# Deferring the attention key-buffer initialisation and the border-key padding on the scalar engine into the first window-attention trip, with the zero fill of the value buffers split on the vector engine

A Trainium2 kernel in raw Bass, reviewed for correctness before it was run.

## The reference

~~~python
import numpy as np
import jax
import jax.numpy as jnp
def _softmax(x, axis=-1):
    return jax.nn.softmax(x, axis=axis)
def _gelu(x):
    return jax.nn.gelu(x, approximate=True)
def _silu(x):
    return jax.nn.silu(x)
def _sigmoid(x):
    return jax.nn.sigmoid(x)
def _layernorm(x, axis=-1, eps=1e-05):
    m = jnp.mean(x, axis=axis, keepdims=True)
    v = jnp.var(x, axis=axis, keepdims=True)
    return (x - m) / jnp.sqrt(v + eps)
def _scatter_add(tgt, idx, src, axis=0):
    return tgt.at[idx].add(src)
def _segment_sum(src, seg, n):
    return jax.ops.segment_sum(src, seg, n)
kernel_name = 'mk_conv_attn_hybrid_d2_conv_nhwc768_r4_42ea50'
def setup_inputs(seed: int=0):
    np.random.seed(seed)
    _w = jnp.asarray
    def _rec_inputs():
        import jax
        import jax.numpy as jnp
        _gk = jax.random.key(seed)
        x = -0.0002221 + 1 * jax.random.normal(jax.random.fold_in(_gk, 1), (8, 16, 16, 192), jnp.float32)
        return x
    x = _rec_inputs()
    def _L0_conv_setup():
        import jax, jax.numpy as jnp
        import numpy as np
        B, H, W, DIM = (8, 16, 16, 192)
        NH = 12
        HD = DIM // NH
        WS = 14
        N = WS * WS
        MLP = 4 * DIM
        EPS = 1e-05
        def layernorm(x, w, b):
            mu = jnp.mean(x, axis=-1, keepdims=True)
            var = jnp.var(x, axis=-1, keepdims=True)
            return (x - mu) * jax.lax.rsqrt(var + EPS) * w + b
        def window_partition(x, ws):
            b, h, w, c = x.shape
            pad_h = (ws - h % ws) % ws
            pad_w = (ws - w % ws) % ws
            x = jnp.pad(x, ((0, 0), (0, pad_h), (0, pad_w), (0, 0)))
            hp, wp = (h + pad_h, w + pad_w)
            x = x.reshape(b, hp // ws, ws, wp // ws, ws, c)
            windows = x.transpose(0, 1, 3, 2, 4, 5).reshape(-1, ws, ws, c)
            return (windows, (hp, wp))
        def window_unpartition(windows, ws, pad_hw, hw):
            hp, wp = pad_hw
            h, w = hw
            b = windows.shape[0] // (hp * wp // ws // ws)
            x = windows.reshape(b, hp // ws, wp // ws, ws, ws, -1)
            x = x.transpose(0, 1, 3, 2, 4, 5).reshape(b, hp, wp, -1)
            return x[:, :h, :w, :]
        key = jax.random.key(seed)
        ks = jax.random.split(key, 8)
        f = lambda k, shape: jax.random.normal(k, shape, jnp.float32) * 0.02
        return {'x': jax.random.normal(ks[0], (B, H, W, DIM), jnp.float32), 'n1_w': jnp.ones((DIM,), jnp.float32), 'n1_b': jnp.zeros((DIM,), jnp.float32), 'qkv_w': f(ks[1], (DIM, 3 * DIM)), 'qkv_b': jnp.zeros((3 * DIM,), jnp.float32), 'proj_w': f(ks[2], (DIM, DIM)), 'proj_b': jnp.zeros((DIM,), jnp.float32), 'rel_pos_h': f(ks[3], (2 * WS - 1, HD)), 'rel_pos_w': f(ks[4], (2 * WS - 1, HD)), 'n2_w': jnp.ones((DIM,), jnp.float32), 'n2_b': jnp.zeros((DIM,), jnp.float32), 'lin1_w': f(ks[5], (DIM, MLP)), 'lin1_b': jnp.zeros((MLP,), jnp.float32), 'lin2_w': f(ks[6], (MLP, DIM)), 'lin2_b': jnp.zeros((DIM,), jnp.float32)}
    _L0_conv_all = _L0_conv_setup()
    _L0_conv_in = {k: v for k, v in _L0_conv_all.items() if k in ('n1_w', 'n1_b', 'qkv_w', 'qkv_b', 'proj_w', 'proj_b', 'rel_pos_h', 'rel_pos_w', 'n2_w', 'n2_b', 'lin1_w', 'lin1_b', 'lin2_w', 'lin2_b')}
    del _L0_conv_all
    def _L1_attn_setup():
        import math
        import jax, jax.numpy as jnp
        import numpy as np
        EMBED_DIM = 192
        NUM_HEADS = 3
        HEAD_DIM = EMBED_DIM // NUM_HEADS
        key = jax.random.key(seed)
        k1, k2, k3 = jax.random.split(key, 3)
        B, S, D = (4, 512, EMBED_DIM)
        inputs = jax.random.normal(k1, (B, S, D), dtype=jnp.float32)
        W_qkv = jax.random.normal(k2, (D, NUM_HEADS * D), dtype=jnp.float32) * (1.0 / math.sqrt(D))
        b_qkv = jnp.zeros((NUM_HEADS * D,), dtype=jnp.float32)
        W_out = jax.random.normal(k3, (D, D), dtype=jnp.float32) * (1.0 / math.sqrt(D))
        b_out = jnp.zeros((D,), dtype=jnp.float32)
        return {'inputs': inputs, 'W_qkv': W_qkv, 'b_qkv': b_qkv, 'W_out': W_out, 'b_out': b_out}
    _L1_attn_all = _L1_attn_setup()
    _L1_attn_in = {k: v for k, v in _L1_attn_all.items() if k in ('W_qkv', 'b_qkv', 'W_out', 'b_out')}
    del _L1_attn_all
    def _L1_ffn_setup():
        import jax, jax.numpy as jnp
        import numpy as np
        key = jax.random.key(seed)
        ks = jax.random.split(key, 6)
        B, N, D, E, S, H = (4, 1024, 192, 4, 256, 768)
        sc = lambda d: 1.0 / np.sqrt(d)
        return {'x': jax.random.normal(ks[0], (B, N, D), dtype=jnp.float32), 'phi': jax.random.normal(ks[1], (E, S, D), dtype=jnp.float32) * sc(D), 'w1': jax.random.normal(ks[2], (E, D, H), dtype=jnp.float32) * sc(D), 'b1': jnp.zeros((E, H), dtype=jnp.float32), 'w2': jax.random.normal(ks[3], (E, H, D), dtype=jnp.float32) * sc(H), 'b2': jnp.zeros((E, D), dtype=jnp.float32)}
    _L1_ffn_all = _L1_ffn_setup()
    _L1_ffn_in = {k: v for k, v in _L1_ffn_all.items() if k in ('phi', 'w1', 'b1', 'w2', 'b2')}
    del _L1_ffn_all
    return {'x': x, 'L0_conv_n1_w': _L0_conv_in['n1_w'], 'L0_conv_n1_b': _L0_conv_in['n1_b'], 'L0_conv_qkv_w': _L0_conv_in['qkv_w'], 'L0_conv_qkv_b': _L0_conv_in['qkv_b'], 'L0_conv_proj_w': _L0_conv_in['proj_w'], 'L0_conv_proj_b': _L0_conv_in['proj_b'], 'L0_conv_rel_pos_h': _L0_conv_in['rel_pos_h'], 'L0_conv_rel_pos_w': _L0_conv_in['rel_pos_w'], 'L0_conv_n2_w': _L0_conv_in['n2_w'], 'L0_conv_n2_b': _L0_conv_in['n2_b'], 'L0_conv_lin1_w': _L0_conv_in['lin1_w'], 'L0_conv_lin1_b': _L0_conv_in['lin1_b'], 'L0_conv_lin2_w': _L0_conv_in['lin2_w'], 'L0_conv_lin2_b': _L0_conv_in['lin2_b'], 'L1_attn_W_qkv': _L1_attn_in['W_qkv'], 'L1_attn_b_qkv': _L1_attn_in['b_qkv'], 'L1_attn_W_out': _L1_attn_in['W_out'], 'L1_attn_b_out': _L1_attn_in['b_out'], 'L1_ffn_phi': _L1_ffn_in['phi'], 'L1_ffn_w1': _L1_ffn_in['w1'], 'L1_ffn_b1': _L1_ffn_in['b1'], 'L1_ffn_w2': _L1_ffn_in['w2'], 'L1_ffn_b2': _L1_ffn_in['b2']}
def reference(x, L0_conv_n1_w, L0_conv_n1_b, L0_conv_qkv_w, L0_conv_qkv_b, L0_conv_proj_w, L0_conv_proj_b, L0_conv_rel_pos_h, L0_conv_rel_pos_w, L0_conv_n2_w, L0_conv_n2_b, L0_conv_lin1_w, L0_conv_lin1_b, L0_conv_lin2_w, L0_conv_lin2_b, L1_attn_W_qkv, L1_attn_b_qkv, L1_attn_W_out, L1_attn_b_out, L1_ffn_phi, L1_ffn_w1, L1_ffn_b1, L1_ffn_w2, L1_ffn_b2):
    import jax
    import jax.numpy as jnp
    def _L0_conv_ref(x, n1_w, n1_b, qkv_w, qkv_b, proj_w, proj_b, rel_pos_h, rel_pos_w, n2_w, n2_b, lin1_w, lin1_b, lin2_w, lin2_b):
        import jax, jax.numpy as jnp
        import numpy as np
        B, H, W, DIM = (8, 16, 16, 192)
        NH = 12
        HD = DIM // NH
        WS = 14
        N = WS * WS
        MLP = 4 * DIM
        EPS = 1e-05
        def layernorm(x, w, b):
            mu = jnp.mean(x, axis=-1, keepdims=True)
            var = jnp.var(x, axis=-1, keepdims=True)
            return (x - mu) * jax.lax.rsqrt(var + EPS) * w + b
        def window_partition(x, ws):
            b, h, w, c = x.shape
            pad_h = (ws - h % ws) % ws
            pad_w = (ws - w % ws) % ws
            x = jnp.pad(x, ((0, 0), (0, pad_h), (0, pad_w), (0, 0)))
            hp, wp = (h + pad_h, w + pad_w)
            x = x.reshape(b, hp // ws, ws, wp // ws, ws, c)
            windows = x.transpose(0, 1, 3, 2, 4, 5).reshape(-1, ws, ws, c)
            return (windows, (hp, wp))
        def window_unpartition(windows, ws, pad_hw, hw):
            hp, wp = pad_hw
            h, w = hw
            b = windows.shape[0] // (hp * wp // ws // ws)
            x = windows.reshape(b, hp // ws, wp // ws, ws, ws, -1)
            x = x.transpose(0, 1, 3, 2, 4, 5).reshape(b, hp, wp, -1)
            return x[:, :h, :w, :]
        shortcut = x
        h = layernorm(x, n1_w, n1_b)
        win, pad_hw = window_partition(h, WS)
        bw = win.shape[0]
        qkv = win.reshape(bw, N, DIM) @ qkv_w + qkv_b
        qkv = qkv.reshape(bw, N, 3, NH, HD).transpose(2, 0, 3, 1, 4)
        qkv = qkv.reshape(3, bw * NH, N, HD)
        q, k, v = (qkv[0], qkv[1], qkv[2])
        scale = HD ** (-0.5)
        attn = jnp.einsum('bqc,bkc->bqk', q * scale, k)
        coords = jnp.arange(WS)[:, None] - jnp.arange(WS)[None, :] + (WS - 1)
        Rh = rel_pos_h[coords]
        Rw = rel_pos_w[coords]
        r_q = q.reshape(-1, WS, WS, HD)
        rel_h = jnp.einsum('bhwc,hkc->bhwk', r_q, Rh)
        rel_w = jnp.einsum('bhwc,wkc->bhwk', r_q, Rw)
        attn = (attn.reshape(-1, WS, WS, WS, WS) + rel_h[:, :, :, :, None] + rel_w[:, :, :, None, :]).reshape(-1, N, N)
        attn = jax.nn.softmax(attn, axis=-1)
        out = jnp.einsum('bqk,bkc->bqc', attn, v)
        out = out.reshape(bw, NH, WS, WS, HD).transpose(0, 2, 3, 1, 4)
        out = out.reshape(bw, WS, WS, DIM) @ proj_w + proj_b
        out = window_unpartition(out, WS, pad_hw, (H, W))
        x = shortcut + out
        h2 = layernorm(x, n2_w, n2_b)
        mlp = jax.nn.gelu(h2 @ lin1_w + lin1_b, approximate=False) @ lin2_w + lin2_b
        return x + mlp
    def _L1_attn_ref(inputs, W_qkv, b_qkv, W_out, b_out):
        import math
        import jax, jax.numpy as jnp
        import numpy as np
        EMBED_DIM = 192
        NUM_HEADS = 3
        HEAD_DIM = EMBED_DIM // NUM_HEADS
        B, S, D = inputs.shape
        qkv = inputs @ W_qkv + b_qkv
        q, k, v = jnp.split(qkv, 3, axis=2)
        def split_heads(x):
            return x.reshape(B, S, NUM_HEADS, HEAD_DIM).transpose(0, 2, 1, 3)
        q, k, v = (split_heads(q), split_heads(k), split_heads(v))
        scale = 1.0 / math.sqrt(HEAD_DIM)
        attn = jnp.einsum('bhsd,bhtd->bhst', q, k) * scale
        causal = jnp.tril(jnp.ones((S, S), dtype=bool))
        attn = jnp.where(causal[None, None], attn, -jnp.inf)
        attn = jax.nn.softmax(attn, axis=-1)
        out = jnp.einsum('bhst,bhtd->bhsd', attn, v)
        out = out.transpose(0, 2, 1, 3).reshape(B, S, D)
        return out @ W_out + b_out
    def _L1_ffn_ref(x, phi, w1, b1, w2, b2):
        import jax, jax.numpy as jnp
        import numpy as np
        logits = jnp.einsum('bnd,esd->bnes', x, phi)
        B, N, E, S = logits.shape
        dispatch = jax.nn.softmax(logits, axis=1)
        combine = jax.nn.softmax(logits.reshape(B, N, E * S), axis=-1).reshape(B, N, E, S)
        slots = jnp.einsum('bnd,bnes->besd', x, dispatch)
        h = jax.nn.gelu(jnp.einsum('besd,edh->besh', slots, w1) + b1[None, :, None, :])
        y = jnp.einsum('besh,ehd->besd', h, w2) + b2[None, :, None, :]
        out = jnp.einsum('besd,bnes->bnd', y, combine)
        return out
    def _gn(v, G=32, eps=1e-05):
        B_, H_, W_, C_ = v.shape
        g = v.reshape(B_, H_, W_, G, C_ // G)
        m = jnp.mean(g, axis=(1, 2, 4), keepdims=True)
        s = jnp.var(g, axis=(1, 2, 4), keepdims=True)
        return ((g - m) / jnp.sqrt(s + eps)).reshape(v.shape)
    def _ln_c(v, eps=1e-06):
        m = jnp.mean(v, axis=-1, keepdims=True)
        s = jnp.var(v, axis=-1, keepdims=True)
        return (v - m) / jnp.sqrt(s + eps)
    def _ln_t(v, eps=1e-05):
        m = jnp.mean(v, axis=-1, keepdims=True)
        s = jnp.var(v, axis=-1, keepdims=True)
        return (v - m) / jnp.sqrt(s + eps)
    def _to_tokens(v):
        B_, H_, W_, C_ = v.shape
        return v.reshape(B_, H_ * W_, C_)
    def _from_tokens(t, like):
        return t.reshape(like.shape)
    x = _L0_conv_ref(x, L0_conv_n1_w, L0_conv_n1_b, L0_conv_qkv_w, L0_conv_qkv_b, L0_conv_proj_w, L0_conv_proj_b, L0_conv_rel_pos_h, L0_conv_rel_pos_w, L0_conv_n2_w, L0_conv_n2_b, L0_conv_lin1_w, L0_conv_lin1_b, L0_conv_lin2_w, L0_conv_lin2_b)
    t = _to_tokens(x)
    t = t + _L1_attn_ref(_ln_t(t), L1_attn_W_qkv, L1_attn_b_qkv, L1_attn_W_out, L1_attn_b_out)
    t = t + _L1_ffn_ref(_ln_t(t), L1_ffn_phi, L1_ffn_w1, L1_ffn_b1, L1_ffn_w2, L1_ffn_b2)
    x = _from_tokens(t, x)
    return x
_drawn_inputs = setup_inputs
def setup_inputs(seed=0):
    import zlib
    import numpy as np
    out = dict(_drawn_inputs(seed))
    spreads = {'L0_conv_n1_w': (1.0, 0.6),
     'L0_conv_n1_b': (0.0, 0.8),
     'L0_conv_qkv_b': (0.0, 0.1),
     'L0_conv_proj_b': (0.0, 0.1),
     'L0_conv_n2_w': (1.0, 0.6),
     'L0_conv_n2_b': (0.0, 0.76),
     'L0_conv_lin1_b': (0.0, 0.1),
     'L0_conv_lin2_b': (0.0, 0.1),
     'L1_attn_b_qkv': (0.0, 0.1),
     'L1_attn_b_out': (0.0, 0.1),
     'L1_ffn_b1': (0.0, 0.1),
     'L1_ffn_b2': (0.0, 0.1)}
    factors = {'L0_conv_qkv_w': 5.37, 'L0_conv_rel_pos_h': 8.0, 'L0_conv_rel_pos_w': 8.0}
    for name, (base, spread) in spreads.items():
        noise = np.random.default_rng([zlib.crc32(name.encode()), seed]).standard_normal(out[name].shape)
        drawn = base * np.exp(spread * noise) if base else spread * noise
        out[name] = jnp.asarray(drawn.astype(out[name].dtype))
    for name, factor in factors.items():
        out[name] = (out[name] * factor).astype(out[name].dtype)
    return out
~~~

## The kernel before

This version passed the check below.

Parts that the change does not touch are left out, as marked.

~~~python
from contextlib import ExitStack
import concourse.bass as bass
from concourse import mybir
P = 128
F32 = mybir.dt.float32
F32R = mybir.dt.float32r
BF16 = mybir.dt.bfloat16
ALU = mybir.AluOpType
ACT = mybir.ActivationFunctionType
AX = mybir.AxisListType
B, H, W, D = 8, 16, 16, 192
T = H * W
TT = T // P
PAIRS = B // 2
NT = 2 * TT
N = NT * P
R1 = D - P
MLP = 4 * D
MC = MLP // P
WS, NH, HD = 14, 12, 16
G, HG = 3, 4
HP = NH // 2
HALF = WS // 2
QT = HALF * WS
QR = HALF * W
EW = W - WS
EREAL = 2 * H * EW
EPAD = WS * WS - EW * EW
EKEYS = EREAL + EPAD
UH = 2
MAIN = 2 * NH // UH
UNITS = MAIN + NH // UH
OUTS = UNITS // 2
V_BANKS = 7, 6, 5
REL_BANKS = (2, 4, 5, 1), (7, 3, 6, 0)
AH, AD = 3, 64
NE, NS = 4, 256
ST = NE * NS // P
CQ, CK, CV = 0, G * P, 2 * G * P
CL1 = CV + D
CA = CL1 + MLP
CAV = CA + 3 * P
CPHI = CA + 3 * D
CW1 = CPHI + NE * NS
WALL = CW1 + NE * MLP
CHUNK = 256
N1, CQB, CKB, N2, L1B = (2 * G + n for n in (0, 4, 6, 8, 12))
E1B = L1B + MC
NCHUNK = WALL // CHUNK
QKV_CHUNKS = -(-CL1 // CHUNK)
QKV = QKV_CHUNKS * CHUNK
A_CHUNKS = CW1 // CHUNK
L2ROW = 96
VB = 7 * HD
EPS = 1e-5
NEG = -1.0e30
def build(nc, x, xe, wall0, wall1, rel, wp, w2a, w2e, bias_cols, bias_rows, b2r, c_ident, c_keys,
          c_border, c_mask, out):
    with ExitStack() as ctx:
        def sb(name, shape, dt=F32):
            return ctx.enter_context(nc.sbuf_tensor(name, shape, dt))
        def sem(name):
            return ctx.enter_context(nc.semaphore(name))
        xres = sb("xres", [P, B * TT, D])
        ws = sb("ws", [P, 4, CW1], F32R)
        with nc.sbuf_tensor("room", [P, 4 * (WALL - CW1)], F32) as room:
# ... lines 67 to 83 left out
        AREA = 16640
        area = sb("area", [P, AREA])
        ps = ctx.enter_context(nc.psum_tensor("ps", [P, 8, 512], F32))
# ... lines 87 to 117 left out
        CAT = MC * N + MC * D
        (_, cqk, cq2, cv, _, cp, cpt, co) = views([
            (CAT,), (2, 2, N), (2, 2, N), (2 * NT, AH, AD + 1), (376,), (2, 3 * P), (2, 3 * P), (NT, D)])
        CU = 2 * AH
        CUNITS = PAIRS * CU
# ... lines 123 to 162 left out
        mm = nc.tensor.matmul
        def product(out_, wcols, xcols, weights_moving=False):
            x0, x1, x2 = xcols
            c0, c1 = wcols
# ... lines 167 to 174 left out
        def scols(a, b):
            return [s[:, a:b] for s in slots]
        def loop(eng, body):
            with eng.Fori(0, PAIRS - 1) as it:
                body(it, True)
# ... lines 180 to 194 left out
        def gated(eng, n):
            eng.sem_inc(gate[n], 1)
        def position_terms(copy, cols, q):
            got = ps[:, REL_BANKS[cols][q], 0:384]
            got = got.rearrange("p (a y k) -> p a y k", k=4, a=2 * G) if cols else \
# ... lines 200 to 208 left out
        def _(sp):
            sp.dma_start(xres[:, 0:NT, :], x[0:N].rearrange("(t p) d -> p t d", p=P)).then_inc(ld_x, 16)
            sp.dma_start(xedge, xe[0]).then_inc(ld_x, 16)
            for k, wall in enumerate((wall0, wall1)):
                sp.dma_start(first[:, k], wall[:, 0:QKV]).then_inc(ld_q, 16)
            for dst, src in ((ident[:], c_ident), (bcol[:], bias_cols), (brow[:], bias_rows), (kc, c_keys),
                             (kec, c_border), (pt[:, 0, 0, 0:P], c_mask)):
                sp.dma_start(dst, src).then_inc(ld_c, 16)
            sp.wait_ge(setup_pool, 3)
            for r in range(HG):
                q = slice(32 * r, 32 * r + 32)
                sp.dma_start(relt[q, :, q], rel[q]).then_inc(ld_p, 16)
            sp.dma_start(xres[:, NT:, :], x[N:].rearrange("(t p) d -> p t d", p=P)).then_inc(ld_r, 16)
# ... lines 222 to 236 left out
        def _(pool):
# ... lines 238 to 243 left out
            def norm_scale(f, tiles, k):
# ... lines 245 to 249 left out
                nc.gpsimd.tensor_tensor(rstd[:, 0:tiles], rstd[:, 0:tiles], mhalf[:, 0:tiles], ALU.pow)\
                    .then_inc(ln_rstd, 1)
            def split_chunk(c, k, experts=False, final=False):
                pool.wait_ge(ld_w, (c - QKV_CHUNKS) * 32 + 32)
                gated(pool, 2)
# ... lines 255 to 266 left out
                if final:
                    return
                cols2 = bass.ds((c + 1) * CHUNK, CHUNK)
                pool.dma_start(stage[:, 0, :], wall0[:, cols2]).then_inc(ld_w, 16)
                pool.dma_start(stage[:, 1, :], wall1[:, cols2]).then_inc(ld_w, 16)
            norm_scale(0, NT + 1, 1)
            pool.dma_start(stage[:, 0, :], wall0[:, QKV:QKV + CHUNK]).then_inc(ld_w, 16)
            pool.dma_start(stage[:, 1, :], wall1[:, QKV:QKV + CHUNK]).then_inc(ld_w, 16)
            k0 = 1
            rest = A_CHUNKS - QKV_CHUNKS
            per = rest // (PAIRS - 1)
            assert per * (PAIRS - 1) == rest
            def body(it, nxt, chunks):
                n = 4 * per + 1
                base = it * n + k0
                pool.wait_ge(ln_split, it + 1)
                pool.wait_ge(a_v, 1 + it * 3)
                gated(pool, 2)
                for k in range(3):
                    nc.gpsimd.tensor_copy(xs[:, k, N + P:].rearrange("p (i y x) -> p i y x", i=2, x=WS),
                                          xs[:, k, 0:N].bitcast(F32).rearrange("p (i y x) -> p i y x", i=2, x=W)[:, :, 0:WS, 0:WS])\
                        .then_inc(a_xw, 1)
                pool.wait_ge(a_ka, it + 1)
                pool.wait_ge(a_kb, it * 2 + 2)
                pool.wait_ge(a_s, 1 + it * UNITS)
                gated(pool, 2)
                kf = ka.rearrange("p g i t -> p (g i) t")
                kef = kae.rearrange("p g i t -> p (g i) t")
                nc.gpsimd.tensor_copy(kef[:, :, 0:WS * EW].rearrange("p a (y x) -> p a y x", x=EW),
                                      kf[:, :, 0:WS * W].rearrange("p a (y x) -> p a y x", x=W)[:, :, :, WS:W])\
                                          .then_inc(a_kae, 1)
                nc.gpsimd.tensor_copy(kef[:, :, EREAL // 2:EREAL], kf[:, :, WS * W:T]).then_inc(a_kae, 1)
                pool.wait_ge(a_qa, it * 4 + 4)
                pool.wait_ge(a_qw, it * 4 + 4)
                gated(pool, 2)
                nc.gpsimd.tensor_copy(qb[:, :, 0:EREAL // 2].rearrange("p a (y x) -> p a y x", x=EW),
                                      qs.rearrange("p a (y x) -> p a y x", x=W)[:, :, :, WS:W]).then_inc(a_qb, 1)
                nc.gpsimd.tensor_copy(qb[:, :, EREAL // 2:EREAL], qs[:, :, WS * W:T]).then_inc(a_qb, 1)
                if nxt:
                    norm_scale(it + 1, NT + 1, base + 1)
                for c in range(chunks):
                    split_chunk(it * per + QKV_CHUNKS + c, base + nxt + 4 * c)
            with pool.Fori(0, PAIRS - 1) as it:
                body(it, True, per)
            body(PAIRS - 1, False, 0)
            k1 = (PAIRS - 1) * (4 * per + 1) + k0
            chunk = A_CHUNKS
            def dispatch_combine(n):
                for s in range(ST):
                    pool.wait_ge(d_rc, n * ST + s + 1)
                    nc.gpsimd.tensor_tensor(dt_[:, s % 4], dt_[:, s % 4],
                                            rcs[:, 2 * s:2 * s + 2].unsqueeze(2).broadcast_to([P, 2, T]), ALU.mult)\
                        .then_inc(d_dn, 1)
                pool.wait_ge(d_bc, n + 1)
# ... lines 321 to 337 left out
        def _(dve):
            V = nc.vector
            start_counts(dve, "dve")
            def tiles_of(n, tiles):
                return [xres[:, n * NT + j, :] for j in range(NT)] + ([xedge] if tiles > NT else [])
            def front_norm(f, n, tiles, used=()):
                front_stats(f, n, tiles)
# ... lines 345 to 386 left out
            def residual(it, banks, ready, n0, done):
                for b in range(2):
                    dve.wait_ge(ready, 2 * n0 + b + 2)
                    rows = xres[:, bass.ds(it * NT + 2 * b, 2), :]
                    V.tensor_tensor(rows, ps[:, banks[b], 0:2 * D].rearrange("p (t d) -> p t d", d=D), rows,
                                    ALU.add).then_inc(done, 1)
            def heads(v_):
                return v_.rearrange("p a (b c) -> p a b c", c=HD)[:, :, 0:5:4, :]
            dve.wait_ge(ld_x, 32)
            front_norm(0, 0, NT + 1)
            dve.wait_ge(ld_c, 16 * 6)
            V.tensor_scalar(bcol[:, G:2 * G], bcol[:, G:2 * G], HD ** -0.5, None, ALU.mult)
            V.tensor_scalar(bcol[:, CQB:CQB + 2], bcol[:, CQB:CQB + 2], AD ** -0.5, None, ALU.mult)\
                .then_inc(setup_dve, 1)
            dve.wait_ge(q_hi, 1)
            V.tensor_tensor(ws[:, 1, 0:QKV], first[:, 0], ws[:, 0, 0:QKV].bitcast(F32), ALU.subtract)
            V.tensor_tensor(ws[:, 3, 0:QKV], first[:, 1], ws[:, 2, 0:QKV].bitcast(F32), ALU.subtract)\
                .then_inc(q_lo, 1)
            front_split(0, NT + 1)
            V.memset(room[:, 0:(NT + 3) * HP * VB], 0.0).then_inc(setup_dve, 1)
            dve.wait_ge(setup_dve, 2)
            for v_ in (ve, vee):
                V.memset(v_.rearrange("p t a (b c) -> p (t a) b c", c=HD)[:, :, 2:7:4, :], 1.0)
            for s in range(3):
                rows = slice(EREAL, P) if s < 2 else slice(0, P)
                V.tensor_copy(heads(vee[rows, s]), brow[rows, 0, :].rearrange("p (a b c) -> p a b c", b=2, c=HD))
            V.tensor_copy(maskb[:], pt[:, 0, 0, 0:P])
            V.tensor_copy(identb[:], ident[:]).then_inc(setup_dve, 1)
            def tokens_split(it, nxt, part):
                if part == 0:
                    dve.wait_ge(a_v, 3 * it + 4)
                    dve.wait_ge(ln_xt, 2 * it + 3)
                    V.tensor_copy(xs[:, 0, 0:N], xt[:, 0, 0:N]).then_inc(a_hi, 1)
                if part == 1:
                    dve.wait_ge(a_hi, 2 * it + 1)
                    V.tensor_tensor(xs[:, 1, 0:N], xt[:, 0, 0:N], xs[:, 0, 0:N].bitcast(F32), ALU.subtract)
                if part == 2:
                    dve.wait_ge(ln_xt, 2 * it + 4)
                    V.tensor_copy(xs[:, 2, 0:N], xt[:, 1, 0:N]).then_inc(ln_hi, 1)
                if part == 3:
                    dve.wait_ge(ln_hi, it + 2)
                    last = V.tensor_tensor(xs[R1:P, 2, 0:N], xt[R1:P, 1, 0:N], xs[R1:P, 2, 0:N].bitcast(F32), ALU.subtract)
                    if not nxt:
                        last.then_inc(ln_split, 1)
                if part == 4 and nxt:
                    dve.wait_ge(ln_xt_e, it + 2)
                    V.tensor_copy(xs[:, 0, N:N + P], xt[:, 0, N:])
                    V.tensor_copy(xs[:, 2, N:N + P], xt[:, 1, N:]).then_inc(a_hi, 1)
                    dve.wait_ge(a_hi, 2 * it + 2)
                    V.tensor_tensor(xs[:, 1, N:N + P], xt[:, 0, N:], xs[:, 0, N:N + P].bitcast(F32), ALU.subtract)
                    V.tensor_tensor(xs[R1:P, 2, N:N + P], xt[R1:P, 1, N:], xs[R1:P, 2, N:N + P].bitcast(F32), ALU.subtract)\
                        .then_inc(ln_split, 1)
            def body_a(it, nxt):
                dve.wait_ge(a_k, it * G + 1)
                for r in range(HG):
                    to = ka[64 * (r % 2):64 * (r % 2) + HD, r // 2 * G].rearrange("p i t -> p (i t)")
                    last = V.tensor_scalar(to, ps[32 * r:32 * r + HD, G, :], HD ** -0.5,
                                           bcol[32 * r:32 * r + HD, G:G + 1], ALU.mult, ALU.add)
                last.then_inc(a_ka, 1)
                for q in range(4):
                    dve.wait_ge(a_rel, it * 4 + q + 1)
                    position_terms(V.tensor_copy, 1, q).then_inc(a_qw, 1)
                for i in range(2):
                    dve.wait_ge(a_v, 1 + it * 3 + i + 1)
                    for t in range(2):
                        V.tensor_tensor(heads(ve[0:QT, 2 * i + t]),
                                        ps[0:QT, V_BANKS[i], t * D:t * D + D].rearrange("p (a b c) -> p a b c", b=2, c=HD),
                                        brow[0:QT, 0, :].rearrange("p (a b c) -> p a b c", b=2, c=HD), ALU.add)\
                                            .then_inc(a_ve, 1)
                dve.wait_ge(a_v, 1 + it * 3 + 3)
                for i in range(2):
                    V.tensor_tensor(heads(vee[0:EREAL, i]),
                                    ps[EREAL * i:EREAL * i + EREAL, V_BANKS[2], 0:D].rearrange("p (a b c) -> p a b c", b=2, c=HD),
                                    brow[0:EREAL, 0, :].rearrange("p (a b c) -> p a b c", b=2, c=HD), ALU.add)\
                                        .then_inc(a_ve, 1)
                base = it * UNITS
# ... lines 463 to 466 left out
                def scaled(d):
                    dve.wait_ge(a_own, it * OUTS + d + 1)
                    for p in range(2):
# ... lines 470 to 472 left out
                        dn = den[64 * p + 32:64 * p + 64, d % 2, 0:n]
                        at = slice(32 * (h % 4), 32 * (h % 4) + 32)
                        to = (ot0 if h < 4 else ot1)[at]
                        if parts == 2:
                            last = V.tensor_tensor(to[:, i * T:i * T + n], po, dn, ALU.mult)
                        else:
                            d3, p3, n3 = (b_.rearrange("p (i t) -> p i t", i=2) for b_ in (to, po, dn))
                            V.tensor_tensor(d3[:, :, 0:WS * W].rearrange("p i (y x) -> p i y x", x=W)[:, :, :, WS:W],
                                            p3[:, :, 0:WS * EW].rearrange("p i (y x) -> p i y x", x=EW),
                                            n3[:, :, 0:WS * EW].rearrange("p i (y x) -> p i y x", x=EW), ALU.mult)
                            last = V.tensor_tensor(d3[:, :, WS * W:T], p3[:, :, EREAL // 2:EREAL],
                                                   n3[:, :, EREAL // 2:EREAL], ALU.mult)
                    last.then_inc(a_on, 1)
                for u in range(UNITS + 6):
                    if u < UNITS:
# ... lines 488 to 492 left out
                        V.tensor_reduce(nm[0:rows, u % 2, 0:UH * parts],
                                        ps[0:rows, b0:b0 + UH, 0:parts * keys].rearrange("p h (t k) -> p h t k", k=keys),
                                        AX.X, ALU.max, negate=True).then_inc(a_nm, 1)
                    if u >= 6 and u % 2 == 0:
                        sums((u - 6) // 2)
# ... lines 498 to 516 left out
            loop(dve, body_b)
            V.memset(cv.rearrange("p a b c -> p (a b c)"), 1.0).then_inc(setup_dve, 1)
            dve.wait_ge(setup_dve, 4)
            def front_low(f, used):
                for s_, v_ in used:
# ... lines 522 to 534 left out
            def maxima(w):
# ... lines 536 to 538 left out
                V.reduce_max(cnm[:, w % 4, 0:1], ps[:, w % 3, 0:P], AX.X, negate=True)
                V.reduce_max(cnm[:, w % 4, 1:2], ps[:, w % 3, P:3 * P], AX.X, negate=True).then_inc(c_nm, 1)
            def normal(w):
                it, u = divmod(w, CU)
# ... lines 543 to 549 left out
                V.tensor_tensor(co[:, 2 * b:2 * b + 2, AD * h:AD * h + AD], po[:, :, 0:AD],
                                rs[:, w % 2, 0:2].unsqueeze(2).broadcast_to([P, 2, AD]), ALU.mult).then_inc(c_on, 1)
            def image_residual(it, b):
                dve.wait_ge(o_proj, 2 * (PAIRS + it) + b + 2)
# ... lines 554 to 584 left out
            def body_d(it, nxt):
                for s in range(ST + 5):
                    if s < ST:
# ... lines 588 to 591 left out
                        V.tensor_reduce(ncm[:, 2 * s:2 * s + 2], ct[:, s, :].rearrange("p (b t) -> p b t", b=2),
                                        AX.X, ALU.max, negate=True).then_inc(d_ncm, 1)
                    if 2 <= s < ST + 2:
                        v = s - 2
# ... lines 596 to 600 left out
                    if s == ST + 1:
                        dve.wait_ge(d_pm, it * ST + ST)
                        V.tensor_reduce(nrm[:], pm, AX.X, ALU.max, negate=True).then_inc(d_nm, 1)
                    if s >= 5 and s % 2 == 0:
                        dve.wait_ge(d_dtr, it * ST + s - 4)
# ... lines 606 to 620 left out
                for e in range(NE):
                    for b in range(2):
# ... lines 623 to 625 left out
                        V.tensor_tensor(yy[:, b, 2 * e:2 * e + 2, 0:D],
                                        ps[:, 4 + b, 0:2 * D].rearrange("p (s d) -> p s d", d=D),
                                        b2row[:, e, :].unsqueeze(1).broadcast_to([P, 2, D]), ALU.add).then_inc(d_ye, 1)
                    if nxt and e == 3:
                        front_split(it + (3 * PAIRS + 1), NT, (d_l, ST * it + ST))
                for k in range(2):
# ... lines 632 to 635 left out
                    for t in range(2):
                        xt_ = xres[:, it * NT + 2 * k + t, :]
                        V.scalar_tensor_tensor(xt_, po[:, t, 0:D], rrs[:, 2 * k + t:2 * k + t + 1], xt_,
                                               ALU.mult, ALU.add).then_inc(d_res, 1)
            loop(dve, body_d)
        @block.scalar
        def _(act):
            A = nc.scalar
            start_counts(act, "act")
            def front_turned(f, tiles, affine):
                for k in range(3 if tiles > NT else 2):
                    front_turned_part(f, affine, k)
            def front_turned_part(f, affine, k):
                def norm(k):
                    if not affine:
                        return {}
                    return dict(scale=bcol[:, affine + k:affine + k + 1], bias=bcol[:, affine + 2 + k:affine + 3 + k])
                if k == 0:
                    act.wait_ge(ln_split, f)
                if k < 2:
                    act.wait_ge(ln_tr, 2 * f + k + 1)
                    A.activation(xt[:, k, 0:N], ps[:, 7, :], ACT.Identity, **norm(k)).then_inc(ln_xt, 1)
                else:
                    act.wait_ge(ln_tr_e, f + 1)
                    for k in range(2):
                        last = A.activation(xt[:, k, N:N + P], ps[:, 7, k * P:k * P + P], ACT.Identity, **norm(k))
                    last.then_inc(ln_xt_e, 1)
            act.wait_ge(ld_q, 32)
            for k in range(2):
                last = A.copy(ws[:, 2 * k, 0:QKV], first[:, k])
            last.then_inc(q_hi, 1)
            act.wait_ge(ld_c, 16 * 6)
            A.copy(ka.rearrange("p a i t -> p (a i) t"), kc.unsqueeze(1).broadcast_to([P, 2 * HP, T]))\
                .then_inc(setup_act, 1)
            front_turned(0, NT + 1, N1)
            A.copy(kae.rearrange("p a i t -> p (a i) t"), kec.unsqueeze(1).broadcast_to([P, 2 * HP, EKEYS]))\
                .then_inc(setup_act, 1)
            act.wait_ge(setup_act, 2)
            act.wait_ge(setup_dve, 1)
            for a in range(HP):
                for r in (0, 1):
                    src = slice(32 * (2 * (a // G) + r), 32 * (2 * (a // G) + r) + HD)
                    last = A.activation(kae[64 * r:64 * r + HD, a, :, EREAL:EKEYS],
                                        kec[src, EREAL:EKEYS].unsqueeze(1).broadcast_to([HD, 2, EPAD]), ACT.Identity,
                                        bias=bcol[src, G + a % G:G + 1 + a % G])
            last.then_inc(setup_act, 1)
            def body_a(it, nxt):
                for g in range(G):
                    act.wait_ge(a_q, it * G + g + 1)
                    A.activation(qraw[:, g, :], ps[:, g, :], ACT.Identity, bias=bcol[:, g:g + 1]).then_inc(a_qraw, 1)
                for g in (1, 2):
                    act.wait_ge(a_k, it * G + g + 1)
                    for r in range(HG):
                        to = ka[64 * (r % 2):64 * (r % 2) + HD, r // 2 * G + g].rearrange("p i t -> p (i t)")
                        last = A.activation(to, ps[32 * r:32 * r + HD, G + g, :], ACT.Identity, scale=HD ** -0.5,
                                            bias=bcol[32 * r:32 * r + HD, G + g:G + g + 1])
                    last.then_inc(a_kb, 1)
                for q in range(4):
                    act.wait_ge(a_rel, it * 4 + q + 1)
                    position_terms(A.copy, 0, q).then_inc(a_qa, 1)
                base = it * UNITS
                for u in range(UNITS + 2):
                    if u >= 2:
                        v = u - 2
                        rows, parts, keys, i, h = unit(v)
                        half, wide = keys // 2, UH * parts * rows
                        act.wait_ge(a_t, base + v + 1)
                        if v >= 4:
                            act.wait_ge(a_o, it * OUTS + v // 2 - 1)
                        A.activation(pts[v % 4][0:half, :, 0:wide], ps[0:half, 4:6, 0:wide], ACT.Copy)\
                            .then_inc(a_pta, 1)
                    if u < UNITS:
                        rows, parts, keys, i, h = unit(u)
                        act.wait_ge(a_nm, base + u + 1)
                        if u >= 3:
                            act.wait_ge(a_t, base + u - 2)
                        for k in range(UH * parts):
                            c0 = k % parts * keys
                            last = A.activation(pp[0:rows, u % 3, k, 0:keys],
                                                ps[0:rows, UH * (u % 2) + k // parts, c0:c0 + keys],
                                                ACT.Exp, bias=nm[0:rows, u % 2, k:k + 1])
                        last.then_inc(a_p, 1)
                    if u in ((5, 9, 13) if nxt else (5, 9)):
                        front_turned_part(it + 1, N1 if nxt else N2, u // 4 - 1)
            loop(act, body_a)
            act.wait_ge(o_res, 1 + 2 * PAIRS)
            def body_b(it, nxt):
                act.wait_ge(b_y, 1 + it * 2)
                for m in range(MC):
                    act.wait_ge(b_h, it * MC + m + 1)
                    A.activation(hT[:, m, :], ps[:, m % 4, :], ACT.Gelu, bias=bcol[:, L1B + m:L1B + m + 1])\
                        .then_inc(b_gelu, 1)
                front_turned(it + (PAIRS + 1), NT, N2 if nxt else 0)
            loop(act, body_b)
            def keys_out(j, k, bank):
                act.wait_ge(c_qk, 3 * j + k + 1)
                if j >= 2:
                    act.wait_ge(c_s, CU * (j - 1))
                if k == 0:
                    A.activation(cqk[:, j % 2, 0, :], ps[:, bank, :], ACT.Identity, scale=AD ** -0.5,
                                 bias=bcol[:, CQB:CQB + 1]).then_inc(c_qt, 1)
                elif k == 1:
                    A.activation(cqk[:, j % 2, 1, :], ps[:, bank, :], ACT.Identity, bias=bcol[:, CKB:CKB + 1])\
                        .then_inc(c_qt, 1)
                else:
                    A.activation(cq2[0:AD, j % 2, 0, :], ps[0:AD, bank, :], ACT.Identity, scale=AD ** -0.5,
                                 bias=bcol[0:AD, CQB + 1:CQB + 2])
                    A.activation(cq2[0:AD, j % 2, 1, :], ps[AD:P, bank, :], ACT.Identity, bias=bcol[AD:P, CKB + 1:CKB + 2])\
                        .then_inc(c_qt, 1)
            def exponentials(w):
                act.wait_ge(c_nm, w + 1)
                if w >= 2:
                    act.wait_ge(c_t, w - 1)
                A.activation(cp[:, w % 2, 0:P], ps[:, w % 3, 0:P], ACT.Exp, bias=cnm[:, w % 4, 0:1])
                A.activation(cp[:, w % 2, P:3 * P], ps[:, w % 3, P:3 * P], ACT.Exp, bias=cnm[:, w % 4, 1:2])\
                    .then_inc(c_p, 1)
            def turned_out(w):
# ... lines 753 to 789 left out
            def body_d(it, nxt):
# ... lines 791 to 816 left out
                for e in range(NE):
# ... lines 818 to 820 left out
                    for m in range(MC):
                        act.wait_ge(d_h, it * NE * MC + e * MC + m + 1)
                        A.activation(hTd[:, m, :], ps[:, (e * MC + m) % 4, :], ACT.Gelu_apprx_tanh,
                                     bias=bcol[:, E1B + e * MC + m:E1B + e * MC + m + 1]).then_inc(d_gelu, 1)
                for s in range(ST):
                    act.wait_ge(d_cs, it * ST + s + 1)
# ... lines 827 to 829 left out
        def _(pe):
# ... lines 831 to 862 left out
            def scores_border(u, h):
                for i in range(2):
                    for k in range(UH):
                        q = slice(64 * k, 64 * k + 64)
                        last = mm(ps[64 * i:64 * i + 64, UH * (u % 2) + k, 0:EKEYS],
                                  qb[q, 2 * operands(h) + i, :], kae[q, operands(h), i, :], start=True, stop=True)
                return last
            def values(d, n):
                rows, parts, keys, i, h = unit(2 * d)
                at, vc = n * parts * rows, slice(n * 3 * HD, n * 3 * HD + 4 * HD)
                for k in range(2) if parts == 2 else ((2, 0, 1), (0, 1, 2))[n]:
                    for p in range(2):
# ... lines 875 to 880 left out
                        else:
                            part = slice(64 * k, 64 * k + 64)
                            last = mm(o[:, part], vee[:, k, h + p, vc], turned[:, 0, at + 64 * k:at + 64 * k + 64],
                                      start=False, stop=False)
                return last
            def queries(g):
                product(ps[:, g, :], (CQ + g * P, CQ + g * P + P), xcols(0, N)).then_inc(a_q, 1)
            def keys_of(g):
                product(ps[:, 3 + g, :], (CK + g * P, CK + g * P + P), xcols(0, N)).then_inc(a_k, 1)
            def body_a(it, nxt):
# ... lines 891 to 894 left out
                for step in range(4):
# ... lines 896 to 902 left out
                    for k in range(4):
                        at = 4 * step + k
                        for cols in range(2):
# ... lines 906 to 909 left out
                            last = mm(to, relt[:, W * cols + at, :],
                                      rows[:, :, :, at] if cols else rows[:, :, at, :], start=True, stop=True)
                    last.then_inc(a_rel, 1)
                pe.wait_ge(a_xw, it * 3 + 3)
                for i in range(2):
                    pe.wait_ge(a_qw, it * 4 + 1 + 2 * i)
                    gated(pe, 0)
                    for t in range(2):
                        at = N + P + (2 * i + t) * QT
                        last = product(ps[0:QT, V_BANKS[i], t * D:t * D + D], (CV, CV + D), xcols(at, at + QT), True)
                    last.then_inc(a_v, 1)
                pe.wait_ge(a_qa, it * 4 + 3)
                gated(pe, 0)
                product(ps[:, V_BANKS[2], 0:D], (CV, CV + D), xcols(N, N + P), True).then_inc(a_v, 1)
                base = it * UNITS
                for u in range(UNITS + 4):
                    if u < UNITS:
                        rows, parts, keys, i, h = unit(u)
                        if u == 0:
                            pe.wait_ge(a_qa, it * 4 + 4)
                            pe.wait_ge(a_qw, it * 4 + 4)
                        if u >= 2:
                            pe.wait_ge(a_p, base + u - 1)
                        if u == MAIN:
                            pe.wait_ge(a_kae, it * 2 + 2)
                            pe.wait_ge(a_qb, it * 2 + 2)
                        gated(pe, 0)
                        (scores_full(u, i, h) if u < MAIN else scores_border(u, h)).then_inc(a_s, 1)
                    if 2 <= u < UNITS + 2:
                        v = u - 2
                        rows, parts, keys, i, h = unit(v)
                        half = keys // 2
                        pe.wait_ge(a_p, base + v + 1)
                        pe.wait_ge(a_pta, 1 + base + v)
                        for k in range(2):
                            for n in range(UH * parts):
                                last = tr(ps[0:half, 4 + k, n * rows:n * rows + rows],
                                          pp[0:rows, v % 3, n, k * half:k * half + half], ident[0:rows, 0:rows])
                        last.then_inc(a_t, 1)
                    if nxt and UNITS <= u < UNITS + G:
                        if u == UNITS:
                            pe.wait_ge(ln_split, it + 2)
                        queries(u - UNITS)
# ... lines 953 to 977 left out
                    for g in (1, 2):
                        keys_of(g)
                pe.wait_ge(a_on, 1 + it * OUTS + OUTS)
                project(0, (6, 7))
            def project(which, banks):
                for j in range(NT):
                    dst = ps[:, banks[j // 2], (j % 2) * D:(j % 2) * D + D]
                    mm(dst, ot0[:, j * P:j * P + P], wproj[:, which, 0, :], start=True, stop=False)
                    last = mm(dst, ot1[0:R1 + 1, j * P:j * P + P], wproj[0:R1 + 1, which, 1, :], start=False, stop=True)
                    if j % 2:
                        last.then_inc(o_proj, 1)
            pe.wait_ge(ln_split, 1)
            for g in range(G):
                queries(g)
            for g in range(G):
                keys_of(g)
            pe.wait_ge(setup_pool, 3)
            pe.wait_ge(setup_dve, 3)
            pe.wait_ge(setup_act, 3)
            pe.wait_ge(ld_r, 32)
            loop(pe, body_a)
            pe.wait_ge(w_split, A_CHUNKS - QKV_CHUNKS)
            pe.wait_ge(o_res, 1 + 2 * PAIRS)
            def body_b(it, nxt):
                pe.wait_ge(ln_split, it + (PAIRS + 1))
                for m in range(MC):
                    pe.wait_ge(b_gelu, 1 + it * MC + max(0, m - 3))
                    product(ps[:, m % 4, :], (CL1 + m * P, CL1 + m * P + P), xcols(0, N)).then_inc(b_h, 1)
                front_turn_part(it + (PAIRS + 1), 0)
                pe.wait_ge(ld_l2, 16)
                pe.wait_ge(b_gelu, 1 + it * MC + MC - 1)
                pe.wait_ge(b_res, 1 + it * 2)
                for j in range(NT):
                    dst = ps[:, 4 + j // 2, (j % 2) * D:(j % 2) * D + D]
                    mm(dst, ot1[L2ROW:L2ROW + 1, 0:P], wproj[L2ROW:L2ROW + 1, 0, 1, :], start=True, stop=False)
                    for m in range(MC):
                        if j == 0 and m == MC - 1:
                            pe.wait_ge(b_gelu, 1 + it * MC + MC)
                        last = mm(dst, hT[:, m, j * P:j * P + P], w2l[:, m, :], start=False, stop=m == MC - 1)
                    if j % 2:
                        last.then_inc(b_y, 1)
                    if j == 1:
                        front_turn_part(it + (PAIRS + 1), 1)
            loop(pe, body_b)
            def keys(j, k, bank):
                product(ps[:, bank, :], (CA + k * P, CA + k * P + P), xcols(0, N)).then_inc(c_qk, 1)
            def image_values(b, bank):
                for t in range(2):
                    at = (2 * b + t) * P
                    last = product(ps[:, bank, t * D:t * D + D], (CAV, CAV + D), xcols(at, at + P), True)
                last.then_inc(c_v, 1)
            def scores(w):
# ... lines 1030 to 1035 left out
                if h < 2:
                    rows = slice(AD * h, AD * h + AD)
                    q, k = cqk[rows, it % 2, 0, :], cqk[rows, it % 2, 1, :]
                else:
                    q, k = cq2[0:AD, it % 2, 0, :], cq2[0:AD, it % 2, 1, :]
                t0 = b * T
                bank = ps[:, w % 3, :]
                mm(bank[:, 0:P], q[:, t0:t0 + P], k[:, t0:t0 + P], start=True, stop=False)
                mm(bank[:, 0:P], identb[:], maskb[:], start=False, stop=True)
                mm(bank[:, P:3 * P], q[:, t0 + P:t0 + T], k[:, t0:t0 + T], start=True, stop=False)
                mm(bank[:, 2 * P:3 * P], identb[:], maskb[:], start=False, stop=True).then_inc(c_s, 1)
            def turning(w):
                if w < 2:
# ... lines 1049 to 1055 left out
            def values_c(w):
# ... lines 1057 to 1063 left out
                bank, v0 = ps[:, 5, :], it % 2 * NT + 2 * b
                mm(bank[:, 0:AD + 1], cpt[:, w % 2, 0:P], cv[:, v0, h, :], start=True, stop=True)
                mm(bank[:, AD + 1:2 * AD + 2], cpt[:, w % 2, P:2 * P], cv[:, v0, h, :], start=True, stop=False)
                mm(bank[:, AD + 1:2 * AD + 2], cpt[:, w % 2, 2 * P:3 * P], cv[:, v0 + 1, h, :], start=False, stop=True)\
                    .then_inc(c_o, 1)
# ... lines 1069 to 1232 left out
INPUTS = ("x", "xe", "wall0", "wall1", "rel", "wp", "w2a", "w2e", "bias_cols", "bias_rows", "b2r", "c_ident", "c_keys",
# ... lines 1234 to 1299 left out
def kernel(**inputs):
# ... lines 1301 to 1304 left out
    args = {k: nc.dram_tensor("in_" + k, laid[k].shape, F32, kind="ExternalInput").ap() for k in INPUTS}
    out = nc.dram_tensor("out", (B * T, D), F32, kind="ExternalOutput").ap()
# ... lines 1307 to 1310 left out
~~~

## The change

The change shortens the start of the kernel. The scalar engine first turns the normalised tokens (`front_turned`), then fills `ka`. It fills `kae` only after the first query evacuation, and it writes the twelve border pads one per unit inside the first trip of `body_a`. The vector engine zeroes the `ve` part of `room` before `front_split` instead of after it. Waits on `setup_act` move to the places that first use each buffer.

~~~diff
--- before.py
+++ after.py
@@ -285,8 +285,9 @@
                 for k in range(3):
                     nc.gpsimd.tensor_copy(xs[:, k, N + P:].rearrange("p (i y x) -> p i y x", i=2, x=WS),
                                           xs[:, k, 0:N].bitcast(F32).rearrange("p (i y x) -> p i y x", i=2, x=W)[:, :, 0:WS, 0:WS])\
                         .then_inc(a_xw, 1)
+                pool.wait_ge(setup_act, 2)
                 pool.wait_ge(a_ka, it + 1)
                 pool.wait_ge(a_kb, it * 2 + 2)
                 pool.wait_ge(a_s, 1 + it * UNITS)
                 gated(pool, 2)
@@ -401,10 +402,11 @@
             dve.wait_ge(q_hi, 1)
             V.tensor_tensor(ws[:, 1, 0:QKV], first[:, 0], ws[:, 0, 0:QKV].bitcast(F32), ALU.subtract)
             V.tensor_tensor(ws[:, 3, 0:QKV], first[:, 1], ws[:, 2, 0:QKV].bitcast(F32), ALU.subtract)\
                 .then_inc(q_lo, 1)
+            V.memset(room[:, 0:NT * HP * VB], 0.0)
             front_split(0, NT + 1)
-            V.memset(room[:, 0:(NT + 3) * HP * VB], 0.0).then_inc(setup_dve, 1)
+            V.memset(room[:, NT * HP * VB:(NT + 3) * HP * VB], 0.0).then_inc(setup_dve, 1)
             dve.wait_ge(setup_dve, 2)
             for v_ in (ve, vee):
                 V.memset(v_.rearrange("p t a (b c) -> p (t a) b c", c=HD)[:, :, 2:7:4, :], 1.0)
             for s in range(3):
@@ -436,8 +438,9 @@
                     V.tensor_tensor(xs[:, 1, N:N + P], xt[:, 0, N:], xs[:, 0, N:N + P].bitcast(F32), ALU.subtract)
                     V.tensor_tensor(xs[R1:P, 2, N:N + P], xt[R1:P, 1, N:], xs[R1:P, 2, N:N + P].bitcast(F32), ALU.subtract)\
                         .then_inc(ln_split, 1)
             def body_a(it, nxt):
+                dve.wait_ge(setup_act, 1)
                 dve.wait_ge(a_k, it * G + 1)
                 for r in range(HG):
                     to = ka[64 * (r % 2):64 * (r % 2) + HD, r // 2 * G].rearrange("p i t -> p (i t)")
                     last = V.tensor_scalar(to, ps[32 * r:32 * r + HD, G, :], HD ** -0.5,
@@ -664,26 +667,25 @@
             for k in range(2):
                 last = A.copy(ws[:, 2 * k, 0:QKV], first[:, k])
             last.then_inc(q_hi, 1)
             act.wait_ge(ld_c, 16 * 6)
+            front_turned(0, NT + 1, N1)
             A.copy(ka.rearrange("p a i t -> p (a i) t"), kc.unsqueeze(1).broadcast_to([P, 2 * HP, T]))\
                 .then_inc(setup_act, 1)
-            front_turned(0, NT + 1, N1)
-            A.copy(kae.rearrange("p a i t -> p (a i) t"), kec.unsqueeze(1).broadcast_to([P, 2 * HP, EKEYS]))\
-                .then_inc(setup_act, 1)
-            act.wait_ge(setup_act, 2)
             act.wait_ge(setup_dve, 1)
-            for a in range(HP):
-                for r in (0, 1):
-                    src = slice(32 * (2 * (a // G) + r), 32 * (2 * (a // G) + r) + HD)
-                    last = A.activation(kae[64 * r:64 * r + HD, a, :, EREAL:EKEYS],
-                                        kec[src, EREAL:EKEYS].unsqueeze(1).broadcast_to([HD, 2, EPAD]), ACT.Identity,
-                                        bias=bcol[src, G + a % G:G + 1 + a % G])
-            last.then_inc(setup_act, 1)
-            def body_a(it, nxt):
+            def border_pads(n):
+                a, r = n // 2, n % 2
+                src = slice(32 * (2 * (a // G) + r), 32 * (2 * (a // G) + r) + HD)
+                return A.activation(kae[64 * r:64 * r + HD, a, :, EREAL:EKEYS],
+                                    kec[src, EREAL:EKEYS].unsqueeze(1).broadcast_to([HD, 2, EPAD]), ACT.Identity,
+                                    bias=bcol[src, G + a % G:G + 1 + a % G])
+            def body_a(it, nxt, first=False):
                 for g in range(G):
                     act.wait_ge(a_q, it * G + g + 1)
                     A.activation(qraw[:, g, :], ps[:, g, :], ACT.Identity, bias=bcol[:, g:g + 1]).then_inc(a_qraw, 1)
+                if first:
+                    A.copy(kae.rearrange("p a i t -> p (a i) t"), kec.unsqueeze(1).broadcast_to([P, 2 * HP, EKEYS]))\
+                        .then_inc(setup_act, 1)
                 for g in (1, 2):
                     act.wait_ge(a_k, it * G + g + 1)
                     for r in range(HG):
                         to = ka[64 * (r % 2):64 * (r % 2) + HD, r // 2 * G + g].rearrange("p i t -> p (i t)")
@@ -714,11 +716,20 @@
                             last = A.activation(pp[0:rows, u % 3, k, 0:keys],
                                                 ps[0:rows, UH * (u % 2) + k // parts, c0:c0 + keys],
                                                 ACT.Exp, bias=nm[0:rows, u % 2, k:k + 1])
                         last.then_inc(a_p, 1)
+                    if first and u < 2 * HP:
+                        if u == 0:
+                            act.wait_ge(setup_act, 2)
+                        last = border_pads(u)
+                        if u == 2 * HP - 1:
+                            last.then_inc(setup_act, 1)
                     if u in ((5, 9, 13) if nxt else (5, 9)):
                         front_turned_part(it + 1, N1 if nxt else N2, u // 4 - 1)
-            loop(act, body_a)
+            body_a(0, True, True)
+            with act.Fori(1, PAIRS - 1) as it:
+                body_a(it, True)
+            body_a(PAIRS - 1, False)
             act.wait_ge(o_res, 1 + 2 * PAIRS)
             def body_b(it, nxt):
                 act.wait_ge(b_y, 1 + it * 2)
                 for m in range(MC):
@@ -930,8 +941,9 @@
                             pe.wait_ge(a_qw, it * 4 + 4)
                         if u >= 2:
                             pe.wait_ge(a_p, base + u - 1)
                         if u == MAIN:
+                            pe.wait_ge(setup_act, 3)
                             pe.wait_ge(a_kae, it * 2 + 2)
                             pe.wait_ge(a_qb, it * 2 + 2)
                         gated(pe, 0)
                         (scores_full(u, i, h) if u < MAIN else scores_border(u, h)).then_inc(a_s, 1)
@@ -992,9 +1004,9 @@
             for g in range(G):
                 keys_of(g)
             pe.wait_ge(setup_pool, 3)
             pe.wait_ge(setup_dve, 3)
-            pe.wait_ge(setup_act, 3)
+            pe.wait_ge(setup_act, 1)
             pe.wait_ge(ld_r, 32)
             loop(pe, body_a)
             pe.wait_ge(w_split, A_CHUNKS - QKV_CHUNKS)
             pe.wait_ge(o_res, 1 + 2 * PAIRS)
~~~

## The check

The check is the build for the chip, then a run in the instruction-level simulator with its race detector on. The run must end, and the outputs must be finite and agree with the reference within bounds. The ways it can end:

A. it passes
B. a data race: two accesses to the same memory (SBUF, PSUM or DRAM) that nothing orders, a PSUM bank conflict among them
C. a semaphore race: a wait that different increments can meet, or an increment or clear that is not ordered with a wait and can change what the wait sees
D. deadlock or hang: instructions wait on each other for ever, whether the build finds the cycle, the simulator stops, or the run times out
E. NaN or inf turns up in an output or on the way
F. wrong values: finite, but they differ from the reference by more than the check allows
G. a read of memory that was never written or still holds another tile's data, or an access out of bounds
H. the build refuses the kernel: no space, an operand or instruction that the hardware rules do not allow, or a check of the builder such as low-precision accumulation
I. the chip stops the program with an error

## The review, before the run

**`setup_act` counts.** The scalar engine still raises it three times: after the `ka` copy, after the `kae` copy, and at `u == 2 * HP - 1`. HP = 6, so the pads run at u = 0..11, and UNITS = 18 leaves room for all twelve. With `a, r = n // 2, n % 2` they cover the old nested loops exactly. Only this engine increments the semaphore and it never clears, so waits for 1, 2 and 3 in later trips pass at once.

**Loop split.** Trip 0, `Fori(1, PAIRS - 1)` and trip 3 give four trips with the same `it` values. Counts such as `it * G + g + 1` are unchanged.

**Deadlock.** PE at u = 12 now needs pad 11, which the scalar engine issues at its u = 11. That trip needs `a_nm` 12, hence `a_s` 13 from PE u = 11. It also needs `a_t` 10 from the transposes of v = 9, also PE u = 11. The token turns at u = 5 and 9 were already ahead of PE's `a_p` 11 wait. Pool's wait for 2 needs only the prologue queries. No cycle appears.

**`kae`.** The copy comes before the Pool writes through `pool.wait_ge(setup_act, 2)`. It comes before the pads through `act.wait_ge(setup_act, 2)` at u = 0. Pool writes columns below EREAL = 64 and the pads write 64..255, so they are disjoint. PE reads after `setup_act` 3, `a_kae` and `a_qb`. The pad bias is ready through `act.wait_ge(setup_dve, 1)`. Safe.

**`ka`, other engines.** DVE writes group 0 after the new `dve.wait_ge(setup_act, 1)`. PE holds `pe.wait_ge(setup_act, 1)` before the loop. Pool reads after 2. Safe.

**`ka`, the scalar engine itself.** `A.copy(ka...)` writes the whole buffer. In trip 0 the same engine writes groups 1 and 2 again with `A.activation(to, ps[32 * r:...` under only `act.wait_ge(a_k, it * G + g + 1)`.

The old prologue had `act.wait_ge(setup_act, 2)` before `body_a`, which covered the `ka` copy too. That wait now stands at u = 0, after the second write.

The waits in between do not close the gap:
- `setup_dve` 1 comes from the `bcol` scaling, which does not depend on the copy.
- `a_q` 1..3 and `a_k` 2..3 come from PE's prologue products.
- Those products run after `ln_split` 1 but before PE's own `setup_act` wait.
- `ln_split` 1 depends on `front_turned`, which now precedes the copy.

So only issue order separates two writes of the same bytes. Elsewhere the kernel puts a self-wait on exactly this pattern. It does so between the `room` zero fill and the 1.0 memsets (`dve.wait_ge(setup_dve, 2)`), and between the `kae` copy and the pads. The Trainium skill's VectorE page warns that the drain between instructions does not make same-engine dependent accesses safe without a semaphore. It measures that for reads after writes, so the write-after-write case here rests on the kernel's own habit. This place deserves the least trust.

**`room`.** The first memset has no increment, but the second, later on the same engine, carries `setup_dve` 2. The wait before the 1.0 memsets therefore covers both. The two ranges, 0..2688 and 2688..4704, join without a gap. If `first` overlaps the `ve` range, the scalar read is ordered by `q_hi`. The vector read would precede the memset on the same engine only by issue order.

**`kec` lifetime.** It is now read until u = 11 of trip 0. Its definition is not shown. If it overlays a buffer of the attention phase such as `pt` or `pp`, the pads would read overwritten data. This is the second doubt.

**Shapes and numerics.** The partition starts, dtypes and arithmetic of the moved instructions are as before. No new instruction form is used.

Chances: A 0.30, B 0.56, C 0.02, D 0.03, E 0.01, F 0.05, G 0.01, H 0.01, I 0.01.

Forecast: B

## The result

The version failed with a data race.

~~~text
RaceCondition: Single-core race (core 0)
WRITE(area) without proper synchronization with prior op WRITE(area) which is Activation instruction #7, but this WRITE is only synchronized with Activation instructions through #6.
Prior Instruction I-2105 : ACT TensorCopy out=[dt.float32@area_set+3840:[[16640, 128], [1, 3072]]] in=[dt.float32@area_set+13568:[[16640, 128], [0, 12], [1, 256]]]  update:S[setup_act]++1
Current Instruction I-2115 : ACT Activation wait:S[a_k]>=2 out=[dt.float32@area_set+4352:[[16640, 16], [1, 512]]] in=[dt.float32@ps_set+2048:[[4096, 16], [1, 512]], dt.float32@bcol_set+4:[[48, 16], [1, 1]], 0.25, 0] func=ActivationFunctionType.Identity 
~~~

## The repair

A later version passed the same check. Against the failing version:

~~~diff
--- before.py
+++ after.py
@@ -669,28 +669,28 @@
             last.then_inc(q_hi, 1)
             act.wait_ge(ld_c, 16 * 6)
             front_turned(0, NT + 1, N1)
             A.copy(ka.rearrange("p a i t -> p (a i) t"), kc.unsqueeze(1).broadcast_to([P, 2 * HP, T]))\
                 .then_inc(setup_act, 1)
             act.wait_ge(setup_dve, 1)
             def border_pads(n):
                 a, r = n // 2, n % 2
                 src = slice(32 * (2 * (a // G) + r), 32 * (2 * (a // G) + r) + HD)
-                return A.activation(kae[64 * r:64 * r + HD, a, :, EREAL:EKEYS],
-                                    kec[src, EREAL:EKEYS].unsqueeze(1).broadcast_to([HD, 2, EPAD]), ACT.Identity,
-                                    bias=bcol[src, G + a % G:G + 1 + a % G])
+                return A.copy(kae[64 * r:64 * r + HD, a, :, EREAL:EKEYS],
+                              bcol[src, G + a % G:G + 1 + a % G].unsqueeze(1).broadcast_to([HD, 2, EPAD]))
             def body_a(it, nxt, first=False):
                 for g in range(G):
                     act.wait_ge(a_q, it * G + g + 1)
                     A.activation(qraw[:, g, :], ps[:, g, :], ACT.Identity, bias=bcol[:, g:g + 1]).then_inc(a_qraw, 1)
                 if first:
                     A.copy(kae.rearrange("p a i t -> p (a i) t"), kec.unsqueeze(1).broadcast_to([P, 2 * HP, EKEYS]))\
                         .then_inc(setup_act, 1)
+                    act.wait_ge(setup_act, 1)
                 for g in (1, 2):
                     act.wait_ge(a_k, it * G + g + 1)
                     for r in range(HG):
                         to = ka[64 * (r % 2):64 * (r % 2) + HD, r // 2 * G + g].rearrange("p i t -> p (i t)")
                         last = A.activation(to, ps[32 * r:32 * r + HD, G + g, :], ACT.Identity, scale=HD ** -0.5,
                                             bias=bcol[32 * r:32 * r + HD, G + g:G + g + 1])
                     last.then_inc(a_kb, 1)
                 for q in range(4):
                     act.wait_ge(a_rel, it * 4 + q + 1)
~~~

## Which parts matter

Each of these was run through the same check:

- only the part of the repair at lines 678 to 680 (from `return A.activation(kae[64 * r:64 * r + HD, a, :, EREAL:EKEYS],`) of the failing version: failed with a data race, as before
- only the part of the repair at lines 688 to 688 (from `for g in (1, 2):`) of the failing version: failed with a data race ("RaceCondition: Single-core race (core 0) / WRITE(area) without proper synchronization with prior op READ(area) which is Activation instruction #51, but this WRITE is only synchronized with Activation instructions through #46. / Prior Instruction I-2165 : ACT Activation out=[dt.float32@area_set+7488:[[16640, 16], [256, 2], [1, 192]]] in=[dt.float32@area_set+14144:[[16640, 16], [0, 2], [1, 192]], dt.float32@bcol_set+4:[[48, 16], [1, 1]], 1, 0] func=ActivationFunctionType.Identity ")

## Why

**First race: the scalar engine overwrites its own `ka` fill with no wait on that fill in between.** From the prologue into trip 0 of `body_a`, that engine does the following in order:
1. It runs `front_turned(0, NT + 1, N1)`.
2. It runs `A.copy(ka...)`, which writes all of `ka` and raises `setup_act` to 1.
3. It writes three `qraw` groups and the `kae` copy.
4. After `act.wait_ge(a_k, it * G + g + 1)` it writes groups 1 and 2 of `ka` through `A.activation(to, ps[32 * r:...`.

The old code had `act.wait_ge(setup_act, 2)` before `body_a`, which also covered the `ka` copy. The change moved that wait to `u == 0`, behind step 4.

The message fits this exactly. The prior write covers 3072 = 12 × 256 elements from offset 3840. The current write starts at 4352 = 3840 + 512, waits for `a_k` 2, reads PSUM offset 2048 (bank 4 = G + 1) and uses `bcol` column 4. That is g = 1, r = 0, in trip 0.

The printed code gives six scalar instructions before the `ka` copy: two `ws` copies, two turns, and two edge turns. The copy is therefore #7. `a_k` comes from PE products that waited for `ln_split` 1. The body of `front_split` is left out, but the tool's #6 fits DVE raising that only after the edge tokens were turned, so it vouches for #6 and no further. PE's `pe.wait_ge(setup_act, 1)` comes after those products, so it adds nothing.

**Second race, hidden behind the first: the pads read `kec` too late.** With only the wait added, the tool reports a write over bytes that #51 (I-2165) read. That instruction's input starts at partition 0 and its bias is `bcol` column 4. So a = 1, r = 0, n = 2, which is the pad issued at u = 2 of trip 0. The old code read `kec` before `body_a`. The change spread those reads over u = 0..11, and its bytes in `area` are reused within that span.

The printed message does not show the writer. Suppose `position_terms` issues four instructions per call (its body is left out) and main units have `parts == 2`. Then pad 2 counts out as #51 and the first `pts` copy, at u = 2, as #46. The `pts[1]` copy at u = 3 waits for `a_t` 2, which PE raises after `a_pta` 2 (the first `pts` copy, if `start_counts`, whose body is left out, gives one count in advance). That would cover exactly #46. This makes `pts[1]` the likely overlay, but it is an inference.

**The repair.** Both parts are needed, as the two partial runs show.
- `act.wait_ge(setup_act, 1)` before the `for g in (1, 2):` loop orders the `ka` copy before the group writes. This is a real ordering. Later trips inherit it.
- The new `border_pads` copies the bias straight from `bcol`, so `kec` is last read by the `kae` copy. This removes the late read instead of adding a wait. It gives the same result only if the `kec` pad columns are zero in those rows. Their contents are not shown, but the passing check supports it.

The `room` memset split, the loop split and the new waits on Pool, DVE and PE are untouched by the repair and play no part.

## On a chip

For `ka`, nothing shown says that two writes from one engine can land out of order; the Trainium skill's VectorE page measures only stale same-engine reads, and four scalar instructions separate the two writes here, so harm is doubtful. The `kec` fault would probably do harm: if the overwrite lands at u = 3 as inferred, pad 4, which reads the same rows 0..15 as pad 2, would take foreign data into the border keys whatever the timing. That rests on the code and the inferred writer, not on a run.

## The review in hindsight

The review was right on the letter and the lines. The deciding step was asking what the removed `act.wait_ge(setup_act, 2)` had covered besides `kae`. It then showed that `a_q`, `a_k` and `ln_split` 1 vouch for `front_turned` but not for the copy now placed after it. The tool's #7 against #6 is that argument in numbers.

Its second doubt, "`kec` lifetime", also proved to be a real race once the first was repaired. The definition of `kec` was left out, so keeping it as a condition was reasonable.

The `room` suspicion can be dropped: the repair leaves those lines alone and passes. No real flaw in the reasoning stands out.

## What to carry to other kernels

When a wait is moved, list every earlier instruction it covered, including those of its own engine, and find for each what orders it now. A self-wait can serve a second buffer that its position does not suggest. When set-up reads are spread into the main loop, check the lifetime of their source in a shared arena as well as that of the destination. After repairing one reported race, look for another behind it: here the first run reported one race, and the second showed only once that one was repaired.
